# A change to a kernel

A Trainium2 kernel in raw Bass for eight cores. Each change is traced through the code before it is run; then its result is given, and at the end why.

## The inputs

The reference program's inputs, by name, type and shape, before any split over the cores:

~~~text
x: float32 [2, 1024, 256]
cond_1024: float32 [2, 256]
L0_cond_wi: float32 [256, 256]
L0_cond_ni: float32 [256]
L0_cond_wf: float32 [256, 256]
L0_cond_nf: float32 [256]
L0_cond_wg: float32 [256, 256]
L0_cond_ng: float32 [256]
L0_cond_wo: float32 [256, 256]
L0_cond_no_: float32 [256]
L0_cond_gn: float32 [256]
L0_cond_wm1: float32 [2048, 256]
L0_cond_nm1: float32 [256]
L0_cond_wm2: float32 [256, 1024]
L0_cond_nm2: float32 [1024]
L0_cond_wa0: float32 [256, 256]
L0_cond_na0: float32 [256]
L0_cond_wa1: float32 [1792, 256]
L0_cond_na1: float32 [256]
L0_cond_wa2: float32 [256, 896]
L0_cond_na2: float32 [896]
L0_cond_wa3: float32 [1536, 256]
L0_cond_ba3: float32 [1536]
L0_cond_na3: float32 [256]
L0_cond_wr: float32 [1536]
L0_cond_wa4: float32 [1536, 1536]
L0_cond_ba4: float32 [1536]
L0_cond_na4: float32 [1536]
L1_cond_Wqkv: float32 [256, 768]
L1_cond_bqkv: float32 [768]
L1_cond_Wproj: float32 [256, 256]
L1_cond_bproj: float32 [256]
L1_cond_W1: float32 [256, 1024]
L1_cond_b1: float32 [1024]
L1_cond_W2: float32 [1024, 256]
L1_cond_b2: float32 [256]
L1_cond_Wt: float32 [256, 1536]
L1_cond_bt: float32 [1536]
L1_cond_g1: float32 [256]
L1_cond_be1: float32 [256]
L1_cond_g2: float32 [256]
L1_cond_be2: float32 [256]
L2_cond_g1: float32 [256]
L2_cond_w_ada1: float32 [512, 256]
L2_cond_b_ada1: float32 [512]
L2_cond_w_qkv: float32 [768, 256]
L2_cond_b_qkv: float32 [768]
L2_cond_w_proj: float32 [256, 256]
L2_cond_b_proj: float32 [256]
L2_cond_g2: float32 [256]
L2_cond_w_ada2: float32 [512, 256]
L2_cond_b_ada2: float32 [512]
L2_cond_w_fc1: float32 [1024, 256]
L2_cond_b_fc1: float32 [1024]
L2_cond_w_fc2: float32 [256, 1024]
L2_cond_b_fc2: float32 [256]
L3_cond_norm1_w: float32 [256]
L3_cond_film1_w: float32 [256, 512]
L3_cond_film1_b: float32 [512]
L3_cond_q_w: float32 [256, 256]
L3_cond_q_b: float32 [256]
L3_cond_k_w: float32 [256, 256]
L3_cond_k_b: float32 [256]
L3_cond_v_w: float32 [256, 256]
L3_cond_v_b: float32 [256]
L3_cond_proj_w: float32 [256, 256]
L3_cond_proj_b: float32 [256]
L3_cond_norm2_w: float32 [256]
L3_cond_film2_w: float32 [256, 512]
L3_cond_film2_b: float32 [512]
L3_cond_mlp_w1: float32 [256, 1024]
L3_cond_mlp_b1: float32 [1024]
L3_cond_mlp_w2: float32 [1024, 256]
L3_cond_mlp_b2: float32 [256]
~~~

## The kernel

This version passes the check below. Parts that the changes do not touch are left out, as marked.

~~~python
from contextlib import ExitStack
import numpy as np
import concourse.bass as bass
from concourse import mybir
F32 = mybir.dt.float32
BF16 = mybir.dt.bfloat16
ACT = mybir.ActivationFunctionType
ALU = mybir.AluOpType
AX = mybir.AxisListType
NCORES, BATCHES = 8, 2
GROUP = NCORES // BATCHES
P = 128
B, L, D = 1, 1024, 256
# ... lines 14 to 23 left out
H, HD = 16, 16
# ... lines 25 to 28 left out
BANK = 512
MAGIC = 1.5 * 2.0 ** 23
def ranges(items):
    at, out = 0, {}
# ... lines 33 to 77 left out
    def upto(self, n):
        return self.sem, self.base + n
# ... lines 80 to 103 left out
def keep_warm(nc, m, bank, n):
    for _ in range(n):
        nc.tensor.transpose(m.ps[:, bank * BANK:bank * BANK + P], m.ident[:, :], m.ident[:, :])
def over_tiles(row, tiles=CT):
# ... lines 108 to 110 left out
        self.whole, self.at = whole, 0
# ... lines 112 to 129 left out
def condition(nc, m, S, io):
# ... lines 131 to 173 left out
        at, n = VECS[name]
        return io["vecs"][at:at + n].partition_broadcast(B)
    def part(name):
        at, n = ADA[name]
# ... lines 178 to 200 left out
    tail = slice(2 * piece // 3, piece)
    act_tail, dve_tail = slice(2 * piece // 3, 5 * piece // 6), slice(5 * piece // 6, piece)
# ... lines 203 to 206 left out
    with nc.Block() as block:
# ... lines 208 to 269 left out
        def _(act):
# ... lines 271 to 317 left out
            big_sum(0, wa4_in[0], 0, slice(0, piece))
            ints("wa2")
            big_sum(1, wa4_in[1], 1, slice(0, piece))
# ... lines 321 to 323 left out
            big_sum(2, wa4_in[2], 2, slice(0, piece))
# ... lines 325 to 327 left out
            big_sum(3, wa4_in[3], 3, slice(0, piece))
            big_sum(4, wa4_in[4], 4, slice(0, piece))
            big_sum(5, wa4_in[LAST], LAST, slice(0, tail.start))
# ... lines 331 to 603 left out
        at, n = W0_RAW[name], W0[name][1]
        return self.m.arena[:, at:at + n]
    def magnitudes(self, act):
        for n, (i, at) in enumerate(self.parts):
# ... lines 608 to 614 left out
        for n, (i, at) in enumerate(self.parts):
# ... lines 616 to 633 left out
        at, n = W0[name]
# ... lines 635 to 638 left out
class LaterParams:
# ... lines 640 to 645 left out
        two = lambda ap: ap.rearrange("b (i d) -> b i d", i=2)
        at = B * PMAX * D
# ... lines 648 to 655 left out
        at, n = COND[name]
# ... lines 657 to 670 left out
        at, n = COND[f"ada{i + 1}"]
# ... lines 672 to 698 left out
    def product(self, pe, j, bank):
        name, block = self.PARTS[j]
        if name == "Wt":
            x, cols = self.m.cond_cols[:, 1, :], slice(block * BANK, (block + 1) * BANK)
        else:
            x, cols = self.m.cond_cols[:, 0, :], slice(0, BANK)
# ... lines 705 to 735 left out
        at, size = VECS[name]
# ... lines 737 to 767 left out
    at, n = PARAMS[f"L{layer}"]
# ... lines 769 to 779 left out
    at = PARAMS[f"L{layer}"][0]
# ... lines 781 to 785 left out
        at, n = WL[name]
        sp.dma_start(raw[:, at:at + n], io[f"w{layer}"][:, at:at + n]).then_inc(done.sem, 16)
def hgrn_gates(nc, m, S, g, io):
# ... lines 789 to 816 left out
    with nc.Block() as block:
# ... lines 818 to 821 left out
        def _(dve):
# ... lines 823 to 875 left out
            for c in range(CH):
                if c == CH - 1:
                    later.to_ternary(dve)
                tiles = slice(c * CT, (c + 1) * CT)
# ... lines 880 to 900 left out
        def _(pe):
            def turn(c):
# ... lines 903 to 931 left out
            turn(0)
# ... lines 933 to 938 left out
            turn(1)
# ... lines 940 to 984 left out
    a.at = 3 * T * D
# ... lines 986 to 990 left out
    a.at = RAW_AT
# ... lines 992 to 1142 left out
def turn_chunk(nc, m, pe, src, c, rows_there, turned, read, tiles=CT):
# ... lines 1144 to 1148 left out
        bank = (6 + k) * BANK
# ... lines 1150 to 1164 left out
        at = 2 * BANK + t * D
# ... lines 1166 to 1174 left out
        at = 2 * BANK + t * D
# ... lines 1176 to 1180 left out
    at = VECS[{2: "L2_b_proj", 3: "L3_proj_b"}[layer]][0] - VECS[LAYER_ROWS[layer][0]][0]
# ... lines 1182 to 1204 left out
def ternary_mlp(nc, m, S, io, layer):
# ... lines 1206 to 1213 left out
        at, n = table[name]
# ... lines 1215 to 1221 left out
        at = VECS["L2_vb"][0]
# ... lines 1223 to 1259 left out
    with nc.Block() as block:
# ... lines 1261 to 1400 left out
        def _(pool):
# ... lines 1402 to 1428 left out
            def low_piece(i):
                cols = slice(i * qkv_n // QKV_PIECES, (i + 1) * qkv_n // QKV_PIECES)
# ... lines 1431 to 1465 left out
        def _(pe):
# ... lines 1467 to 1482 left out
            def up(i, part):
# ... lines 1484 to 1491 left out
                for j in range(HID // BANK):
                    cols = slice(part * HID + j * BANK, part * HID + (j + 1) * BANK)
# ... lines 1494 to 1660 left out
        a.at = AHEAD_AT
        self.rows, self.dq = a.f32(1, CT, D), a.f32(2, CT)
# ... lines 1663 to 1764 left out
        at, n = WL[name]
# ... lines 1766 to 1772 left out
def attention_rows(nc, m, S, io, layer):
# ... lines 1774 to 1782 left out
    a.at = T * D
    qf = a.f32(4, CW)
    a.at = 2 * T * D + STACK_WORDS
# ... lines 1786 to 1798 left out
    at, n = WL["qkv"]
# ... lines 1800 to 1803 left out
    with nc.Block() as block:
        @block.sync
        def _(sp):
# ... lines 1807 to 1809 left out
            def write_pair(c, pair):
                for half, (src, done) in enumerate(zip(halves, (qk_high, qk_low))):
                    sp.wait_ge(*done.upto(4 * c + 2 * (pair + 1)))
                    sp.dma_start(io["qk"][half, pair::2, :, c * CW:(c + 1) * CW].rearrange("b p n -> p b n"),
                                 src[:, c, pair::2, :]).then_inc(qk_out[pair].sem, 16)
# ... lines 1815 to 1929 left out
                    if dense:
                        act.wait_ge(*qk_mm.upto(4 * c + n + 1))
                        src = m.ps[:, i * BANK:(i + 1) * BANK]
                    else:
                        act.wait_ge(*scaled.upto(4 * c + n + 1))
                        src = qf[:, i, :]
                    nc.scalar.activation(q_high[c][i], src, ACT.Identity, bias=qk_bias[i]).then_inc(qk_high.sem, 1)
                    if n == 1 and c + 1 < CH:
                        turned_rows(c + 1)
                if not dense and c + 1 < CH:
                    scale_rows(c + 1)
        @block.tensor
        def _(pe):
            def turn(c):
                if dense:
                    turn_chunk(nc, m, pe, hf[:, c % 2] if c else first.rows[:, 0], c, first.of(c, film_ready), turned, low_ready)
                    return
                if c:
                    pe.wait_ge(*dq_ready.upto(c))
                    keep_warm(nc, m, 4, 20)
                turn_chunk(nc, m, pe, hf[:, c % 2] if c else first.rows[:, 0], c, first.of(c, film_ready), turned, high_ready)
                pe.wait_ge(*high_ready.upto(2 * (c + 1)))
                for t in range(CT):
                    mm = nc.tensor.matmul(m.ps[:, 6 * BANK + t * P:6 * BANK + (t + 1) * P], dq[:, c % 2, t:t + 1].to_broadcast([P, P]),
                                          m.ident[:, :], start=True, stop=True)
                mm.then_inc(dq_mm.sem, 1)
            def qk_products(c):
                p = c % 2
                pe.wait_ge(*(low_ready if dense else high_ready).upto(2 * (c + 1)))
                for n, i in enumerate(QK_ORDER):
                    if c:
                        pe.wait_ge(*(qk_low if dense else scaled).upto(4 * (c - 1) + n + 1))
                    cols = slice(i * P, (i + 1) * P)
                    if dense:
                        pairs = [(w[j][:, k, cols], (high, low)[l][:, p, k, :]) for k in range(KD) for j, l in ((0, 0), (0, 1), (1, 0))]
                    else:
                        pairs = [(w[0][:, k, cols], high[:, p, k, :]) for k in range(KD)]
                    split_products(nc, m.ps[:, i * BANK:(i + 1) * BANK], pairs).then_inc(qk_mm.sem, 1)
                    if n == (1 if dense else 3) and c + 1 < CH:
                        turn(c + 1)
            def v_products(c):
                p = c % 2
                if c:
                    pe.wait_ge(*v_ready.upto(CT * c))
                cols = slice(2 * D, 3 * D)
                for t in range(CT):
                    toks = slice(t * P, (t + 1) * P)
                    if dense:
                        pairs = [((high, low)[l][:, p, k, toks], w[j][:, k, cols]) for k in range(KD) for j, l in ((0, 0), (0, 1), (1, 0))]
                    else:
                        pairs = [(high[:, p, k, toks], w[0][:, k, cols]) for k in range(KD)]
                    mm = split_products(nc, m.ps[:, 4 * BANK + t * D:4 * BANK + (t + 1) * D], pairs)
                    if t % 2:
                        mm.then_inc(v_mm.sem, 1)
            turn(0)
            for c in range(CH):
                qk_products(c)
            if not dense:
                keep_warm(nc, m, 4, 40)
            for c in range(CH):
                v_products(c)
            keep_warm(nc, m, 6, WARM_ROWS)
    first.close(S)
    S.close(var_ready=CH - 1, rstd_ready=CH - 1, film_ready=CH - 1, turned=2 * CH, high_ready=2 * CH, low_ready=2 * CH if dense else 0, qk_mm=4 * CH,
            qk_high=4 * CH, qk_low=4 * CH, v_mm=2 * CH, v_ready=T, dq_mm=0 if dense else CH, dq_ready=0 if dense else CH,
            scaled=0 if dense else 4 * CH, qk_out0=32 * CH, qk_out1=32 * CH, cols_in=16 if layer == 1 else 0,
            rows_in=ROW_LOADS, film_in=16 * B)
SHIFT = 3 * HD
HALF_ROWS = P // 2
LOADS = 12
TWO_ONES = float(np.array([0x3F803F80], np.uint32).view(np.float32)[0])
AHEAD = TB // CT * (B - 1)
SLOTS = 3
HALF = L // 2
NH = 2 * NG
TQ = HALF // P
UNITS = HG * TQ * 2
STEP_UNITS = UNITS // TB
STEP_ORDER = (("keys", 0), "tile", ("keys", 1), ("values", 0), "tile", "tile", ("values", 1), "tile")
OUT_STEP = 2
# ... lines 2010 to 2017 stand in the diff
    i = h // 2
    return i // (H // HG), i % (H // HG), h % 2
class Stacks:
    def __init__(self, m, S, io):
        a = Arena(m.arena)
        a.at = 2 * T * D
        self.q, self.k = a.bf16(STACKS, HG // 2, L), a.bf16(STACKS, HG // 2, L)
        self.key_words = m.arena[:, 2 * T * D + STACK_WORDS // 2:2 * T * D + STACK_WORDS]
        self.arrived = S(*(f"stack_in{i}" for i in range(STACKS)))
        self.preset, self.first_in = S("preset", "first_in")
        self.io = io
    def load(self, sp, i):
        b, hg, _ = place(2 * i)
        cols = slice(b * L, (b + 1) * L)
        self._queries(sp, i % STACKS, hg, slice(0, L), cols, self.arrived[i % STACKS])
        self._keys(sp, i % STACKS, hg, slice(0, L), cols, self.arrived[i % STACKS])
    def load_first_keys(self, sp, c):
        cols = slice(c * HALF, (c + 1) * HALF)
        self._keys(sp, 0, place(0)[1], cols, cols, self.first_in)
    def load_first_queries(self, sp, c):
        cols = slice(c * HALF, (c + 1) * HALF)
        self._queries(sp, 0, place(0)[1], cols, cols, self.arrived[0] if c else self.first_in)
    def _rows(self, half, blk, hg, odd, cols):
        rows = self.io["qk"][half, blk + hg // 2, 64 * (hg % 2):64 * (hg % 2) + 64, cols]
        return rows.rearrange("(j two p) n -> two p j n", two=2, p=HD)[odd]
    def _queries(self, sp, s, hg, to, cols, arrived):
        for odd in range(2):
            for r, half in enumerate((0, 0, 1)):
                at = HALF_ROWS * odd + r * HD
                sp.dma_start(self.q[at:at + HD, s, :, to], self._rows(half, 0, hg, odd, cols)).then_inc(arrived.sem, 16)
    def _keys(self, sp, s, hg, to, cols, arrived):
        for odd in range(2):
            for r, half in enumerate((0, 1, 0)):
                at = HALF_ROWS * odd + r * HD
                sp.dma_start(self.k[at:at + HD, s, :, to], self._rows(half, 2, hg, odd, cols)).then_inc(arrived.sem, 16)
    def clear(self, pool):
        for odd in range(2):
            pool.memset(self.key_words[HALF_ROWS * odd + 32:HALF_ROWS * (odd + 1), :], TWO_ONES).then_inc(self.preset.sem, 1)
def attention(nc, m, S, io, layer):
    s_mm, maxed, neg_ready, max_turned, max_read = S("s_mm", "maxed", "neg_ready", "max_turned", "max_read")
    row_in = S(*(f"row_in{i}" for i in range(2)))
    st_mm, exped, pv_mm, ot_ready, o_turned, normed, v_copied, ones_set = S(
        "st_mm", "exped", "pv_mm", "ot_ready", "o_turned", "normed", "v_copied", "ones_set")
    w_high, = S("w_high")
    pair_mm, pair_read, qk_out1 = S("pair_mm", "pair_read", "qk_out1")
    negated, = S("negated")
    high_pieces = [(name, WL[name][0] + at, BANK) for name in LATER for at in range(0, WL[name][1], BANK)] if layer == 1 else []
    later_in = dict(zip(LATER, S(*(f"next_in_{n}" for n in LATER))))
    stacks = Stacks(m, S, io)
    stack_in, q_st, k_st = stacks.arrived, stacks.q, stacks.k
    a = Arena(m.arena)
    v = a.f32(T, D)
    o_rows = a.f32(T, D)
    a.at += STACK_WORDS
    v_st = a.f32(2, TB, HG, 32)
    prob = a.f32(SLOTS, HG, HALF)
    o_t = a.f32(2, HALF)
    maxes, neg = a.f32(2, UNITS // 2, 2), a.f32(2, UNITS // 2)
    max_t, first_max_t = a.bf16(2, P), a.bf16(HALF)
    rec = a.f32(2, TQ, HG)
    above = a.f32(FIRST_PAIRS, 2, HALF)
    minus_k = a.bf16(HG // 2, HALF)
    assert a.at <= RAW_AT + WL["proj"][0]
    m.o = o_rows
    scale = HD ** -0.5
    ch = m.dve_chain
    steps = NH * TB
    units = FIRST_UNITS + (NH - 1) * UNITS
    def first_col(pair, odd):
        return (2 * (pair // TQ) + odd) * TQ + pair % TQ
    def unit_at(u):
        if u < FIRST_UNITS:
            return 0, first_col(*divmod(u, 2)), 1
        h, n = divmod(u - FIRST_UNITS, UNITS)
        two, half, odd = n // 4, n // 2 % 2, n % 2
        return h + 1, (2 * (two // TQ) + odd) * TQ + two % TQ, half
    def last_of(h):
        return FIRST_UNITS + h * UNITS
    fills = {step: [] for step in range(-1, steps)}
    done, last_turn = 0, steps
    for step in fills:
        upto = min(FIRST_UNITS + STEP_UNITS * (step + 1) + AHEAD_UNITS, units)
        if step == last_turn:
            fills[step].append(("turn", NH - 1))
        for u in range(done, upto):
            fills[step].append(("unit", u))
            h, n = divmod(u - FIRST_UNITS, UNITS)
            if u >= FIRST_UNITS and n + 1 == (TURN_BEHIND if h else 2):
                fills[step].append(("turn", h))
# ... lines 2107 to 2121 left out
    def shift_row(j):
        return slice(HALF_ROWS * (j % 2) + SHIFT, HALF_ROWS * (j % 2) + SHIFT + 1)
    RING = (0, 1, 7)
    PV_BANK = 6 * BANK
    def ring_bank(x):
        return RING[slot_of[x] % len(RING)] * BANK
    def first_shifts(eng, odd):
        eng.dma_start(q_st[shift_row(odd), 0, :, 0:HALF], first_max_t[odd:HG:2, :]).then_inc(row_in[0].sem, 16)
    with nc.Block() as block:
        @block.sync
        def _(sp):
            def load_maxima(h):
# ... lines 2134 to 2137 left out
                for j in range(HG if h else 0):
                    sp.dma_start(q_st[shift_row(j), s, j // 2, q * HALF:(q + 1) * HALF],
# ... lines 2140 to 2170 left out
                                           v[:, b * TB + t, hg * HG * HD:(hg + 1) * HG * HD].rearrange("p (j d) -> p j d", j=HG))
                    if t < TB - 1:
                        m.pool_chain.mark(ins)
                ins.then_inc(v_copied.sem, 1)
        @block.tensor
        def _(pe):
            def fill(x):
                n, bank = slot_of[x], ring_bank(x)
                if n >= len(RING):
                    what, j = ring[n - len(RING)]
                    pe.wait_ge(*{"unit": maxed, "turn": max_read, "out": normed}[what].upto(j + 1))
                if x[0] == "out":
                    turn_outputs(x[1], bank)
                    return
                if x[0] == "turn":
                    pe.wait_ge(*neg_ready.upto(x[1] + 1))
                    if x[1] == 0:
                        for t in range(TQ):
                            mm = nc.tensor.transpose(m.ps[0:HG, bank + t * P:bank + (t + 1) * P], neg[:, 0, t::TQ], m.ident[:, :])
                        mm.then_inc(max_turned.sem, 1)
                        return
                    nc.tensor.transpose(m.ps[0:HG * TQ, bank:bank + P], neg[:, x[1] % 2, :], m.ident[:, :]).then_inc(max_turned.sem, 1)
                    return
                h, col, half = unit_at(x[1])
                i = h // 2
                if h == 1 and x[1] == last_of(0):
                    pe.wait_ge(*stack_in[0].upto(16 * LOADS // 2))
                if h and h % 2 == 0 and x[1] == last_of(h - 1):
                    pe.wait_ge(*stack_in[i % STACKS].upto(loaded(i % STACKS, i // STACKS + 1)))
                row_scores(h, col, half, bank).then_inc(s_mm.sem, 1)
            def row_scores(h, col, half, bank):
                s, j, q = h // 2 % STACKS, col // TQ, TQ * (h % 2) + col % TQ
                rows = slice(HALF_ROWS * (j % 2), HALF_ROWS * (j % 2) + SHIFT)
                return nc.tensor.matmul(m.ps[:, bank:bank + BANK], q_st[rows, s, j // 2, q * P:(q + 1) * P],
                                        k_st[rows, s, j // 2, half * BANK:(half + 1) * BANK], start=True, stop=True)
            def spread(pair):
                if pair >= 2:
                    pe.wait_ge(*pair_read.upto(pair - 1))
                for n in range(2):
                    if n and pair == 0:
                        pe.wait_ge(*negated.upto(1))
                    for odd in range(2):
                        bank, col = (2 + 2 * (pair % 2) + odd) * BANK, first_col(pair, odd)
                        j, t = divmod(col, TQ)
                        rows = slice(HALF_ROWS * odd, HALF_ROWS * odd + SHIFT)
                        keys = minus_k[rows, j // 2, :] if n else k_st[rows, 0, j // 2, 0:HALF]
                        mm = nc.tensor.matmul(m.ps[:, bank:bank + BANK], q_st[rows, 0, j // 2, t * P:(t + 1) * P], keys,
                                              start=(n == 0), stop=(n == 1))
                mm.then_inc(pair_mm.sem, 1)
            def key_scores(step, r):
                h, t = step // TB, step % TB
                s, q = h // 2 % STACKS, h % 2
                if t == 0 and r == 0:
                    pe.wait_ge(*row_in[q].upto(rows_of(h)))
                if step:
                    pe.wait_ge(*exped.upto(2 * (step - 1) + r + 1))
                for j in (2 * r, 2 * r + 1):
                    bank = (2 + j) * BANK
                    rows = slice(HALF_ROWS * (j % 2), HALF_ROWS * (j % 2) + SHIFT + 1)
                    mm = nc.tensor.matmul(m.ps[:, bank:bank + BANK], k_st[rows, s, r, t * P:(t + 1) * P],
                                          q_st[rows, s, r, q * HALF:(q + 1) * HALF], start=True, stop=True)
                mm.then_inc(st_mm.sem, 1)
            def values(step, r):
                h, t = step // TB, step % TB
                if r == 0:
                    if t == 0:
                        if h % 2 == 0:
                            pe.wait_ge(*v_copied.upto(h // 2 + 1))
                        if h:
                            pe.wait_ge(*ot_ready.upto(h))
                    pe.wait_ge(*exped.upto(2 * step + 2))
                cols = slice(r * HALF // 2, (r + 1) * HALF // 2)
                for j in range(HG):
                    mm = nc.tensor.matmul(m.ps[32 * j:32 * j + 32, PV_BANK + cols.start:PV_BANK + cols.stop], v_st[:, h // 2 % 2, t, j, :],
                                          prob[:, step % SLOTS, j, cols], start=(t == 0 and r == 0), stop=(t == TB - 1 and r == 1))
                if r:
                    mm.then_inc(pv_mm.sem, 1)
            def turn_outputs(h, bank):
                pe.wait_ge(*ot_ready.upto(h + 1))
                for t in range(TQ):
# ... lines 2251 to 2256 stand in the diff
            for what in FIRST_FILLS:
                if what == "pair":
                    spread(pair)
# ... lines 2260 to 2268 stand in the diff
                for what in STEP_ORDER:
                    if what == "tile":
                        if tiles:
                            fill(tiles.pop(0))
                    elif what[0] == "keys":
                        key_scores(step, what[1])
                    elif step:
                        values(step - 1, what[1])
                for x in tiles:
                    fill(x)
            for r in range(2):
                values(steps - 1, r)
            keep_warm(nc, m, 2, WARM_END)
            fill(("out", NH - 1))
        @block.vector
        def _(dve):
            def tile_max(x):
                if x[0] != "unit":
                    return
                u = x[1]
                h, col, half = unit_at(u)
                bank = ring_bank(x)
                dve.wait_ge(*s_mm.upto(u + 1))
                if h == 0:
                    dve.wait_ge(*pair_read.upto(u // 2 + 1))
                    more = above[:, u // 2, u % 2, :]
                    nc.vector.tensor_tensor_reduce(more, m.ps[:, bank:bank + BANK], more, 1.0, LOWEST, ALU.add, ALU.max,
                                                   accum_out=maxes[:, 0, col, 0:1]).then_inc(maxed.sem, 1)
                    return
                nc.vector.tensor_reduce(maxes[:, h % 2, col, half:half + 1], m.ps[:, bank:bank + BANK], AX.X, ALU.max).then_inc(maxed.sem, 1)
                if u == units - 1:
                    negate(h)
                elif h >= 2 and u == last_of(h - 1):
                    negate(h - 1)
            def negate(h):
                dve.wait_ge(*maxed.upto(last_of(h)))
                if h >= 2:
                    dve.wait_ge(*max_turned.upto(h - 1))
                nc.vector.tensor_reduce(neg[:, h % 2, :], maxes[:, h % 2, :, :] if h else maxes[:, 0, :, 0:1], AX.X, ALU.max, negate=True).then_inc(neg_ready.sem, 1)
            def normalize(h):
                b, hg, q = place(h)
                dve.wait_ge(*o_turned.upto(h + 1))
                bank = ring_bank(("out", h))
                src = m.ps[:, bank:bank + BANK].rearrange("p (t j d) -> p t j d", t=TQ, j=HG)
                ch.link(dve, nc.vector.reciprocal(rec[:, q, :, :], src[:, :, :, HD]))
                tile = b * TB + q * TQ
                dst = o_rows[:, tile:tile + TQ, hg * HG * HD:(hg + 1) * HG * HD].rearrange("p t (j d) -> p t j d", j=HG)
                nc.vector.tensor_tensor(dst, src[:, :, :, 0:HD], rec[:, q, :, :].unsqueeze(3).to_broadcast([P, TQ, HG, HD]),
                                        ALU.mult).then_inc(normed.sem, 1)
            dve.wait_ge(*stacks.first_in.upto(16 * 3 * LOADS // 2))
            whole = HALF_ROWS + SHIFT
            nc.vector.tensor_scalar(minus_k[0:whole, :, :], k_st[0:whole, 0, :, HALF:L], -1.0, None, ALU.mult).then_inc(negated.sem, 1)
            for n, x in enumerate(early):
                if n == FIRST_UNITS:
                    negate(0)
                tile_max(x)
            for step in range(steps):
                if step % TB == OUT_STEP + 1 and step > TB:
                    normalize(step // TB - 1)
                for x in fills_of(step):
                    tile_max(x)
                if AHEAD and layer == 2 and step == steps - TB + OUT_STEP + 2:
                    dve.wait_ge(*normed.upto(NH // B))
                    dve.wait_ge(*v_copied.upto(NG // B))
                    for c in range(AHEAD):
                        ch.mark(quantize_outputs(nc, m, dve, c))
            normalize(NH - 1)
        @block.scalar
        def _(act):
            def exps(step):
                for r in range(2):
                    act.wait_ge(*st_mm.upto(2 * step + r + 1))
                    if step >= SLOTS and r == 0:
                        act.wait_ge(*pv_mm.upto(step - SLOTS + 1))
                    nc.scalar.activation(prob[:, step % SLOTS, 2 * r:2 * r + 2, :].rearrange("p j n -> p (j n)"),
                                         m.ps[:, (2 + 2 * r) * BANK:(4 + 2 * r) * BANK], ACT.Exp, scale=scale).then_inc(exped.sem, 1)
            def read_outputs(h):
                act.wait_ge(*pv_mm.upto(TB * (h + 1)))
                if h >= 2:
                    act.wait_ge(*o_turned.upto(h - 1))
                nc.scalar.activation(o_t[:, h % 2, :], m.ps[:, PV_BANK:PV_BANK + HALF], ACT.Copy).then_inc(ot_ready.sem, 1)
            def read_maxima(h):
# ... lines 2351 to 2353 left out
                bank = ring_bank(("turn", h))
                if h == 0:
                    nc.scalar.activation(first_max_t[0:HG, :], m.ps[0:HG, bank:bank + HALF], ACT.Copy).then_inc(max_read.sem, 1)
# ... lines 2357 to 2365 left out
            for pair in range(FIRST_PAIRS):
                act.wait_ge(*pair_mm.upto(pair + 1))
                bank = (2 + 2 * (pair % 2)) * BANK
                nc.scalar.activation(above[:, pair, :, :].rearrange("p j n -> p (j n)"), m.ps[:, bank:bank + L], ACT.Relu).then_inc(pair_read.sem, 1)
            act.wait_ge(*qk_out1.upto(0))
            for x in early:
                if x[0] == "turn":
                    read_maxima(x[1])
            for step in range(steps):
                exps(step)
                for x in fills_of(step):
                    if x[0] == "turn":
# ... lines 2378 to 2384 left out
    S.close(s_mm=units, maxed=units, pair_mm=FIRST_PAIRS, pair_read=FIRST_PAIRS, negated=1, neg_ready=NH, max_turned=NH, max_read=NH, st_mm=2 * steps,
# ... lines 2386 to 2402 left out
def projection(nc, m, S, layer):
# ... lines 2404 to 2406 left out
    at, n = WL["proj"]
    w = [m.w[:, h * WL_COLS + at:h * WL_COLS + at + n].rearrange("p (k n) -> p k n", k=KD) for h in range(2 if dense else 1)]
    a = Arena(m.arena)
    a.at = 2 * T * D
# ... lines 2411 to 2415 left out
    with nc.Block() as block:
        @block.vector
        def _(dve):
# ... lines 2419 to 2427 left out
            def pair_of(c, half):
                t = c * CT + 2 * half
                at = out_bank(c, 2 * half)
                return slice(t, t + 2), m.ps[:, at:at + 2 * D].rearrange("p (t d) -> p t d", t=2)
# ... lines 2432 to 2458 left out
        def _(pool):
            following.root(m, pool)
            for n in range(CT // 2, T // 2):
                tiles = slice(2 * n, 2 * n + 2)
# ... lines 2463 to 2482 left out
        def _(pe):
            def turn(c):
# ... lines 2485 to 2495 left out
            if dense:
                turn(0)
            for c in range(CH):
                if not dense:
                    keep_warm(nc, m, 0, 10 if c else 30)
                    turn(c)
                    keep_warm(nc, m, 0, 8)
                elif c + 1 < CH:
                    turn(c + 1)
                pe.wait_ge(*(low_ready if dense else high_ready).upto(2 * (c + 1)))
                for t in range(CT):
                    toks = slice(t * P, (t + 1) * P)
# ... lines 2508 to 2514 left out
def dense_mlp(nc, m, S, io, layer):
# ... lines 2516 to 2528 left out
        at, n = WL[name]
# ... lines 2530 to 2534 left out
        eps, rows, gate, bias = 1e-5, (4, 5), 6, lambda b: m.param(b, 7)
    else:
        at = VECS["L3_mlp_b2"][0] - VECS[LAYER_ROWS[3][0]][0]
        eps, rows, gate, bias = 1e-6, (2, 3), None, lambda b: m.srow[:, at:at + D]
# ... lines 2539 to 2546 left out
    with nc.Block() as block:
# ... lines 2548 to 2642 left out
        def _(pe):
            def turn(c):
                turn_chunk(nc, m, pe, hf[:, c % 2] if c else first.rows[:, 0], c, first.of(c, film_ready), turned, low_ready)
            def up(c):
                pe.wait_ge(*low_ready.upto(2 * (c + 1)))
                for j in range(KH):
# ... lines 2649 to 2652 left out
                    cols = slice(j * P, (j + 1) * P)
                    pairs = [(w_up[i][:, k, cols], (high, low)[l][:, c % 2, k, :]) for k in range(KD) for i, l in ((0, 0), (0, 1), (1, 0))]
                    split_products(nc, m.ps[:, bank:bank + BANK], pairs).then_inc(up_mm.sem, 1)
            def down(c):
                pe.wait_ge(*hid_low.upto(KH * (c + 1)))
                for t in range(CT):
# ... lines 2659 to 2662 left out
                    toks = slice(t * P, (t + 1) * P)
                    pairs = [((h_high, h_low)[l][:, c % 2, j, toks], w_down[i][:, j, :]) for j in range(KH) for i, l in ((0, 0), (0, 1), (1, 0))]
                    split_products(nc, m.ps[:, at:at + D], pairs).then_inc(out_mm.sem, 1)
            for c in range(CH + 2):
# ... lines 2667 to 2672 left out
                if c < CH:
                    turn(c)
# ... lines 2675 to 2716 left out
def wide_rows(nc, m, S, io):
# ... lines 2718 to 2727 left out
    a.at = WIDE_AT + OT * D
# ... lines 2729 to 2736 left out
        at, n = WL[name]
        return m.w[:, h * WL_COLS + at:h * WL_COLS + at + n]
    def raw_part(name):
        at, n = WL[name]
# ... lines 2741 to 2751 left out
    with nc.Block() as block:
# ... lines 2753 to 2807 left out
        def _(pool):
            def halve_values(c):
                tiles = slice(c * CT, (c + 1) * CT)
# ... lines 2811 to 2842 left out
        def _(pe):
            def turn(c):
                turn_chunk(nc, m, pe, hf[:, c % 2] if c else first.rows[:, 0], c, first.of(c, film_ready), turned, low_ready,
                           CT if c < CH else OT)
            def qk_products(c):
                pe.wait_ge(*low_ready.upto(KD * (c + 1)))
                for k in range(KD):
# ... lines 2850 to 2852 left out
                    cols = slice(i * P, (i + 1) * P)
                    pairs = [(w[j][:, d, cols], (high, low)[l][:, c % 2, d, 0:width(c)]) for d in range(KD) for j, l in ((0, 0), (0, 1), (1, 0))]
                    split_products(nc, qk_part(c, k)[0], pairs).then_inc(qk_mm.sem, 1)
            def v_products(c):
                if c:
                    pe.wait_ge(*v_ready.upto(CT // 2 * c))
                cols = slice(2 * D, 3 * D)
                for t in range(CT):
                    toks = slice(t * P, (t + 1) * P)
# ... lines 2862 to 2865 left out
            turn(0)
            for c in range(CH):
                qk_products(c)
                if c + 1 == CH:
                    turn(CH)
                v_products(c)
                if c + 1 < CH:
                    turn(c + 1)
# ... lines 2874 to 2879 left out
def wide_attention(nc, m, S, layer):
# ... lines 2881 to 2884 left out
    a.at = WIDE_AT
# ... lines 2886 to 2894 left out
    with nc.Block() as block:
        @block.gpsimd
        def _(pool):
            tiles = slice((CH - 1) * CT, CH * CT)
# ... lines 2899 to 2904 left out
        def _(pe):
            def scores(g):
                if g >= 2:
                    pe.wait_ge(*exped.upto(g - 1))
                for half in range(L // BANK):
                    keys = slice(half * BANK, (half + 1) * BANK)
# ... lines 2911 to 2914 left out
            def turn(g):
# ... lines 2916 to 2932 left out
            for g in range(OT + 1):
# ... lines 2934 to 2937 left out
                if g < OT:
                    turn(g)
                    keep_warm(nc, m, 6 + g % 2, 40 if g == 0 else 24)
# ... lines 2941 to 2988 left out
def own_projection(nc, m, S):
    turned, high_ready, low_ready, out_mm = S("turned", "high_ready", "low_ready", "out_mm")
    at, n = WL["proj"]
    w = [m.w[:, h * WL_COLS + at:h * WL_COLS + at + n].rearrange("p (k n) -> p k n", k=KD) for h in range(2)]
    a = Arena(m.arena)
    a.at = WIDE_AT + OT * D
# ... lines 2995 to 2997 left out
    with nc.Block() as block:
# ... lines 2999 to 3015 left out
        def _(pe):
            turn_chunk(nc, m, pe, m.o, 0, None, turned, low_ready, OT)
            keep_warm(nc, m, 0, 10)
            pe.wait_ge(*low_ready.upto(KD))
            for t in range(OT):
                toks = slice(t * P, (t + 1) * P)
# ... lines 3022 to 3025 left out
def own_mlp(nc, m, S):
# ... lines 3027 to 3035 left out
        at, n = WL[name]
# ... lines 3037 to 3040 left out
    at = VECS["L3_mlp_b2"][0] - VECS[LAYER_ROWS[3][0]][0]
# ... lines 3042 to 3044 left out
        bank = j % UP_BANKS * BANK
# ... lines 3046 to 3048 left out
    with nc.Block() as block:
# ... lines 3050 to 3075 left out
        def _(pe):
            def up(j):
                if j >= UP_BANKS:
                    pe.wait_ge(*gelu_ready.upto(j - UP_BANKS + 1))
                cols = slice(j * P, (j + 1) * P)
                pairs = [(w_up[i][:, k, cols], (high, low)[l][:, 0, k, 0:OW]) for k in range(KD) for i, l in PAIRS]
                split_products(nc, up_out(j), pairs).then_inc(up_mm.sem, 1)
            def down(j):
                pe.wait_ge(*hid_low.upto(j + 1))
                for t in range(OT):
                    toks = slice(t * P, (t + 1) * P)
# ... lines 3087 to 3128 left out
        m.ps = ctx.enter_context(nc.psum_tensor("ps", [P, 8 * BANK], F32))
# ... lines 3130 to 3204 left out
~~~

## The check

Each version is built for the chip and then run in the instruction-level simulator with its race detector on. The run must end, and the outputs must be finite and agree with the reference within bounds. A version can fail by a data race, a semaphore race, a deadlock, NaN or inf, wrong values, a read of memory that it has not written, or a refusal by the build. The simulator fills memory that was never written with NaN and refuses most reads of bytes that still belong to an earlier tile. The race detector takes semaphore waits and drains, with what follows from them, as order. Queue order serves between TensorE's matmuls and transposes, except in the row-tile case below; on another engine it does not order a compute instruction's write after an earlier compute instruction's read, whatever the distance. It also counts as data races, when nothing orders them, two engines on one PSUM bank and 32-partition quadrant, reads included; two matmuls from different row tiles of one tiling mode into one bank and quadrant; and two Pool instructions in which different Q7 cores both read or both write the same 16 partitions, the cores being counted from each operand's start partition. A wait on an engine's compute instruction covers its earlier compute instructions. Most reads of SBUF or PSUM bytes last written under another tensor's name are refused, padding included.

## Change 1, to the kernel above

~~~diff
--- before.py
+++ after.py
@@ -2010,8 +2010,8 @@
 FIRST_UNITS = HG * TQ
 FIRST_PAIRS = FIRST_UNITS // 2
 LOWEST = -3.0e38
-WARM_ROWS, WARM_FIRST, WARM_UNIT, WARM_END = 20, 10, 1, 10
-AHEAD_UNITS = 10
+WARM_ROWS, WARM_FIRST, WARM_UNIT, WARM_TURN, WARM_END = 20, 10, 1, 3, 10
+AHEAD_UNITS = 14
 TURN_BEHIND = 4
 FIRST_FILLS = ("pair",) * 2 + ("unit",) + ("unit", "unit", "pair") * (FIRST_PAIRS - 2) + ("unit",) * 3
 def place(h):
@@ -2251,6 +2251,13 @@
                     at = bank + t * P
                     mm = nc.tensor.transpose(m.ps[:, at:at + P], o_t[:, h % 2, t * P:(t + 1) * P], m.ident[:, :])
                 mm.then_inc(o_turned.sem, 1)
+            def warm_halves(n):
+                pe.wait_ge(*pair_read.upto(FIRST_PAIRS - 1))
+                for _ in range(n):
+                    for odd in range(2):
+                        rows = slice(HALF_ROWS * odd, HALF_ROWS * odd + SHIFT)
+                        bank = (2 + odd) * BANK
+                        nc.tensor.matmul(m.ps[:, bank:bank + BANK], q_st[rows, 0, 0, 0:P], k_st[rows, 0, 0, 0:HALF], start=True, stop=True)
             keep_warm(nc, m, PV_BANK // BANK, WARM_FIRST)
             pe.wait_ge(*stacks.first_in.upto(16 * 3 * LOADS // 2))
             tiles, pair = list(early), 0
@@ -2260,9 +2267,13 @@
                     pair += 1
                 else:
                     fill(tiles.pop(0))
+                    if pair == FIRST_PAIRS:
+                        warm_halves(WARM_UNIT)
             for x in tiles:
+                if x[0] == "turn":
+                    warm_halves(WARM_TURN)
                 fill(x)
-                keep_warm(nc, m, PV_BANK // BANK, WARM_UNIT)
+                warm_halves(WARM_UNIT)
             pe.wait_ge(*pair_read.upto(FIRST_PAIRS))
             for step in range(steps):
                 tiles = fills_of(step)
~~~

### Trace

1. Hunks in order.
 - Constants: `WARM_TURN` = 3 is new, and `AHEAD_UNITS` goes from 10 to 14. This alters `fills`, hence `early`, the ring slots, and the step at which each unit and turn runs.
 - New `warm_halves(n)`: a wait on `pair_read`, then matmuls into banks 2 and 3 reading `q_st` and `k_st` slot 0.
 - Early loop: `warm_halves(WARM_UNIT)` follows each unit once `pair == FIRST_PAIRS`. `warm_halves(WARM_TURN)` precedes a turn, and the trailing `keep_warm` on bank 6 becomes `warm_halves`.

2. Numbers. L = 1024 gives HALF = 512, TQ = 4 and, with L // P tiles, TB = 8. The partition slices `32 * j` over HG fit HG = 4. So FIRST_UNITS = 16, FIRST_PAIRS = 8, UNITS = 32, STEP_UNITS = 4. With B = 1 and H = 16 there are four groups, so NH = 8, steps = 64 and units = 16 + 7·32 = 240. `FIRST_FILLS` holds 2 + 6 = 8 pairs and 1 + 12 + 3 = 16 units, consistent with both counts.

3. Does `warm_halves` overwrite a pair that ScalarE has yet to read? Pair p lies in `(2 + 2 * (pair % 2) + odd) * BANK`: pair 6 in banks 2 and 3, pair 7 in banks 4 and 5. The wait is `pair_read.upto(FIRST_PAIRS - 1)` = 7. ScalarE increments once per pair in order, so 7 means pairs 0 to 6 are read. The first call comes in the final three units, after `pair` has reached 8, so spread(7) is already issued. ScalarE may still be reading pair 7, but in banks 4 and 5. The Trainium skill's page on PSUM makes the hazard bank × quadrant, and the banks differ. VectorE at this time reads ring banks 0, 1 and 7 and SBUF `above`. No collision follows.

4. Can that wait hang? pair_read 7 needs pair_mm 7, from spread(6), earlier on TensorE. ScalarE's pair loop waits only on `pair_mm`, and the later wait `pair_read.upto(FIRST_PAIRS)` remains. Only ScalarE raises this semaphore, so no second increment can meet it. The printed part gives no cycle.

5. Are the row tiles a conflict? `rows` is 0:48 with bank 2 and 64:112 with bank 3. spread sends odd = 0 to banks 2 and 4 and odd = 1 to banks 3 and 5. key_scores uses bank 2 + j with rows starting at 64·(j % 2), so bank 2 sees start 0 and bank 3 start 64. K is 48 or 49, both inside a 64-row half. Each of these banks therefore sees one row tile throughout this phase; repeated writes to it are TensorE writes in program order. Row_scores of either parity goes to banks 0, 1 and 7, never 2 or 3. The line `bank = (2 + odd) * BANK` closes this.

6. Are the operands written and stable? `pe.wait_ge(*stacks.first_in.upto(16 * 3 * LOADS // 2))` is 288 = 18 DMAs × 16: both key halves and queries 0:512. warm_halves reads columns 0:128 of q and 0:512 of k, rows 0:48 and 64:112, block 0: bytes that spread also reads.
 - The second query load writes columns 512:1024.
 - `first_shifts` writes rows 48 and 112, excluded by `+ SHIFT` as the slice end.
 - Any slot 0 reload must come after the later reads of it by units and key_scores; a wait on those covers the earlier warm matmuls. The SP lines that gate it are left out.
 The shapes are bf16 [48,128] and [48,512], with a 512-column fp32 output: one bank, legal.

7. Does later use of banks 2 and 3 see warm results? key_scores(0) writes each bank with start=True over all 512 columns and 128 partitions, and ScalarE waits `st_mm`, which covers the earlier warm matmuls. The warm results are never consumed. Bank 6 loses some transposes; its first real writer starts with `start=(t == 0 and r == 0)`, so nothing depended on them. For r = 1, t = 0 the start flag is off, but the r = 0 start cleared the whole bank on those quadrants, so those columns overwrite.

8. Now AHEAD_UNITS = 14. Early: min(16 + 0 + 14, 240) = 30, units 0 to 29, with turn 0 after u = 17 (n = 1). The tail after the 16 first units is u16, u17, turn 0, u18 to u29. u16 waits `stack_in[0]` at 96, the six second-half query DMAs. turn 0 waits neg_ready 1; VectorE runs negate(0) at list index 16, needing maxed 16 from units already issued. u20 reuses turn 0's ring slot and waits max_read 1. ScalarE runs `read_maxima(0)` after its pair loop and before any exps, so it does not need step 0. Whether `early` equals fills[-1] stands in left-out lines.

9. A middle trip. Step s issues units up to 16 + 4(s+1) + 14. u48 (first of h = 2) moves to step 4 and waits for stack 1. turn 1 follows u51: at step 5, formerly step 6, after the second of four units. Its slot is needed again three items on, the first tile of step 6, after key_scores(5) has let ScalarE reach `read_maxima(1)`. The outputs stay near step 2 of each eight and the turns at step 5, so those two do not meet in one step. The steps around an output still hold four units, so the local distance from "out" to its slot's next use does not change.

10. Does the earlier lead ask for a stack slot still in use? If STACKS = 2, u112 (h = 4) needs slot 0 reloaded. It is issued at step s with 30 + 4(s+1) > 112: s = 20. The former readers, key_scores of h = 1, end with step 15. For h = 6, u176 comes at s = 36, against h = 3 ending with step 31. That leaves four steps of slack each time. The SP gates are left out; a gate on the old users' completion would be met.

11. Do `neg`, `maxes` and the shift rows survive? negate(h) waits `max_turned.upto(h - 1)`, which is turn h−2, the last reader of that slot. negate(1) runs at u48; h = 3 first writes `maxes[:, 1]` at u80, whose s_mm follows a PE ring wait on a later maxed, so read and write are ordered by semaphore. The shift row for h goes out around step 8h − 3. Under two stacks the prior reader is h − 4, long finished; `row_in[q]` was last waited on by TensorE at step 8(h − 2), also earlier.

12. The end. At step 52 units 238 and 239 remain (formerly at step 53), then negate(7). Turn 7 thus comes no later than before relative to step 56, subject to the left-out `last_turn` assignment. `S.close` counts are unchanged: units, NH and FIRST_PAIRS do not depend on the lead.

13. Weighing. No fault is found. The riskiest new access is the warm write to banks 2 and 3 while ScalarE may still read pair 7. It is closed by `pe.wait_ge(*pair_read.upto(FIRST_PAIRS - 1))` together with pair 7 lying in banks 4 and 5. The residue is the hidden SP gating and slot code under the longer lead, where a hang would be the likeliest failure. The forecast is a pass.

Verdict before the run: it passes the check (chance of passing: 88 in 100).

### Result

The version passed the check. It also gave the right result on a Trainium2 chip.

## Why change 1 passed

A near version failed with a data race:

~~~text
PsumBankConflict: PSUM bank conflict (core 0): PE WRITE(ps) and the earlier PE WRITE(ps) both use PSUM bank 6, partitions 0-31, and nothing orders them: the earlier instruction is PE instruction #703 and engine PE is only synchronized with PE instructions through #691. PSUM collision: two Tensor Engine matmuls from different row tiles (stationary operands at SBUF partitions 0 and 64, tiling mode 64x128) write the same PSUM bank quadrant (partitions 0-127 and 0-127) without ordering. The PE array runs different row tiles of one tiling mode concurrently; on trn2 this is NRT error 1004 (PSUM_COLLISION) at 4 or more fp32 columns per matmul and silently wrong sums at 1-2 columns.
[cut]
~~~

From that version to this one:

~~~diff
--- before.py
+++ after.py
@@ -2253,8 +2253,10 @@
                 mm.then_inc(o_turned.sem, 1)
             def warm_halves(n):
+                pe.wait_ge(*pair_read.upto(FIRST_PAIRS - 1))
                 for _ in range(n):
                     for odd in range(2):
                         rows = slice(HALF_ROWS * odd, HALF_ROWS * odd + SHIFT)
-                        nc.tensor.matmul(m.ps[:, PV_BANK:PV_BANK + HALF], q_st[rows, 0, 0, 0:P], k_st[rows, 0, 0, 0:HALF], start=True, stop=True)
+                        bank = (2 + odd) * BANK
+                        nc.tensor.matmul(m.ps[:, bank:bank + BANK], q_st[rows, 0, 0, 0:P], k_st[rows, 0, 0, 0:HALF], start=True, stop=True)
             keep_warm(nc, m, PV_BANK // BANK, WARM_FIRST)
             pe.wait_ge(*stacks.first_in.upto(16 * 3 * LOADS // 2))
~~~

The easiest place to break is the `for odd in range(2)` loop in `warm_halves`. Its matmuls use stationary rows 0:48 and 64:112, which are two row tiles. By the message's rule, backed by the skill's PSUM page, different row tiles of one tiling mode may not write one bank and quadrant unordered; queue order does not serve there.

`bank = (2 + odd) * BANK` gives each row tile its own bank: start 0 in bank 2, start 64 in bank 3. `spread` and `key_scores` use the same pairing in those banks.

The near version sent both to `m.ps[:, PV_BANK:PV_BANK + HALF]`, bank 6. Its message names bank 6, stationary partitions 0 and 64 and mode 64x128. The colliding pair is likely two neighbouring `warm_halves` matmuls; the message gives only #703, not a source line.

Moving to banks 2 and 3 creates a second need, since pair 6 lies there until ScalarE reads it. `pe.wait_ge(*pair_read.upto(FIRST_PAIRS - 1))` waits for 7 reads, pairs 0 to 6, while pair 7 occupies banks 4 and 5. Dropping that wait was not run. The warm sums are never read: `key_scores` overwrites both banks with `start=True`.

The trace in hindsight. The forecast was right. Step 5 decided it by matching row start to bank, and step 3 closed the ScalarE read of pair 6. Recounted: 30 early units, `turn` 0 after u17, u48 at step 4, turn 1 at step 5, u112 at step 20, u176 at step 36, the last two units at step 52. Step 10 supposed `STACKS` = 2 and left-out load gates; steps 8, 9 and 12 leaned on unprinted lines for `early`, the place of the outputs and `last_turn`. The pass settles the hang doubt under the longer lead in the simulator, and the chip run gave the right result.

To carry over. When filler matmuls use row halves of the PE array, check that each row tile writes its own PSUM bank, or that a wait or an explicit drain orders the writes that share one. Then check that the borrowed bank's last reader on another engine has been waited for.
